# A change to a kernel

A Trainium2 kernel in Tile. Each change is traced through the code before it is run; then its result is given, and at the end why.

## The inputs

From the reference program:

~~~python
kernel_name = 'mk_gnn_resnorm_d1_gnn_r8_b42399'
_drawn_inputs = setup_inputs
def setup_inputs(seed: int=0):
    np.random.seed(seed)
    _w = jnp.asarray
    def _rec_inputs():
        import jax
        import jax.numpy as jnp
        _gk = jax.random.key(seed)
        x = -0.000202 + 1 * jax.random.normal(jax.random.fold_in(_gk, 1), (12500, 128), jnp.float32)
        _s = jax.random.randint(jax.random.fold_in(_gk, 2), (200000,), 0, 12500, jnp.int32)
        _d = jax.random.randint(jax.random.fold_in(_gk, 3), (200000,), 0, 12500, jnp.int32)
        _loop = jnp.arange(12500, dtype=jnp.int32)
        src = jnp.concatenate([_s, _d, _loop])
        dst = jnp.concatenate([_d, _s, _loop])
        _o = jnp.argsort(dst, stable=True)
        src = src[_o]
        dst = dst[_o]
        return (x, src, dst)
    x, src, dst = _rec_inputs()
    def _L0_gnn_setup():
        import jax, jax.numpy as jnp
        import numpy as np
        N_NODES = 6250
        N_EDGES = 100000
        IN_FEAT = 128
        OUT_FEAT = 128
        key = jax.random.key(seed)
        ks = jax.random.split(key, 9)
        s = 1.0 / np.sqrt(IN_FEAT)
        return {'x': jax.random.normal(ks[0], (N_NODES, IN_FEAT), dtype=jnp.float32), 'src': jax.random.randint(ks[1], (N_EDGES,), 0, N_NODES), 'dst': jax.random.randint(ks[2], (N_EDGES,), 0, N_NODES), 'W1': jax.random.uniform(ks[3], (IN_FEAT, OUT_FEAT), jnp.float32, -s, s), 'b1': jax.random.uniform(ks[4], (OUT_FEAT,), jnp.float32, -s, s), 'W2': jax.random.uniform(ks[5], (OUT_FEAT, 1), jnp.float32, -s, s), 'b2': jax.random.uniform(ks[6], (1,), jnp.float32, -s, s), 'W4': jax.random.uniform(ks[7], (IN_FEAT, OUT_FEAT), jnp.float32, -s, s), 'b4': jax.random.uniform(ks[8], (OUT_FEAT,), jnp.float32, -s, s)}
    _L0_gnn_all = _L0_gnn_setup()
    _L0_gnn_in = {k: v for k, v in _L0_gnn_all.items() if k in ('W1', 'b1', 'W2', 'b2', 'W4', 'b4')}
    del _L0_gnn_all
    return {'x': x, 'src': src, 'dst': dst, 'L0_gnn_W1': _L0_gnn_in['W1'], 'L0_gnn_b1': _L0_gnn_in['b1'], 'L0_gnn_W2': _L0_gnn_in['W2'], 'L0_gnn_b2': _L0_gnn_in['b2'], 'L0_gnn_W4': _L0_gnn_in['W4'], 'L0_gnn_b4': _L0_gnn_in['b4']}
def setup_inputs(seed=0):
    import zlib
    import numpy as np
    out = dict(_drawn_inputs(seed))
    spreads = {}
    factors = {'L0_gnn_b1': 26.638}
    for name, (base, spread) in spreads.items():
        noise = np.random.default_rng([zlib.crc32(name.encode()), seed]).standard_normal(out[name].shape)
        drawn = base * np.exp(spread * noise) if base else spread * noise
        out[name] = jnp.asarray(drawn.astype(out[name].dtype))
    for name, factor in factors.items():
        out[name] = (out[name] * factor).astype(out[name].dtype)
    return out
~~~

## The kernel

This version passes the check below. Parts that the changes do not touch are left out, as marked.

~~~python
from contextlib import ExitStack, contextmanager
import concourse.bass as bass
import concourse.tile as tile
from concourse import mybir
from concourse.bass import IndirectOffsetOnAxis, ds
from concourse.masks import make_identity
from concourse._compat import with_exitstack
F32 = mybir.dt.float32
BF16 = mybir.dt.bfloat16
F16 = mybir.dt.float16
I32 = mybir.dt.int32
U16 = mybir.dt.uint16
AF = mybir.ActivationFunctionType
OP = mybir.AluOpType
AX = mybir.AxisListType
SP = mybir.EngineType.SP
IN_ORDER = {mybir.EngineType.PE, mybir.EngineType.DVE, mybir.EngineType.Activation}
P = 128
# ... lines 19 to 28 stand in the diff
G = 4
TC = 8
TG = 7
NZ = 7
NW = 4
AHEAD = 4
LB = 5
NH = 8
NX = NH // 2
FIRST = P // K
# ... lines 39 to 45 stand in the diff
RG = 4
# ... lines 47 to 73 stand in the diff
@with_exitstack
def gnn_resnorm(
    ctx: ExitStack,
    tc: tile.TileContext,
    x: bass.AP,
    src: bass.AP,
    dst: bass.AP,
    W1: bass.AP,
# ... lines 82 to 86 left out
    out: bass.AP,
):
    nc = tc.nc
    N = x.shape[0]
    E = src.shape[0]
    E1 = PLAIN * BE
    NS = PLAIN - (E1 - E) // CE
    NF = PLAIN + (E - E1) // CE
# ... lines 95 to 101 stand in the diff
    chunks = [(n0, P, TC) for n0 in range(0, N - P * TC + 1, P * TC)]
    n0 = len(chunks) * P * TC
    while n0 < N:
        t = max(1, (N - n0) // P)
        p_ = min(P, (N - n0) // t)
        chunks.append((n0, p_, t))
        n0 += p_ * t
    const = ctx.enter_context(tc.tile_pool(name="const", bufs=1))
# ... lines 110 to 112 left out
    ep = ctx.enter_context(tc.tile_pool(name="edges", bufs=1))
    pp = ctx.enter_context(tc.tile_pool(name="placed", bufs=2))
    sets = [(s0, min(S2, NS - s0), min(S2, NF - s0)) for s0 in range(PLAIN, NS, S2)]
    placed = {0: (const.tile([P, K, PLAIN], I32, name="src0"),
                  const.tile([P, K, PLAIN], BF16, name="rel0"),
                  const.tile([P, K, PLAIN], BF16, name="off0"))}
# ... lines 119 to 126 left out
    def load(i):
        s0, n, full = sets[i]
        es = ep.tile([P, WL], I32, name="es")
        ed = ep.tile([P, WL], I32, name="ed")
        bb = ep.tile([P, 1], I32, name="bb")
        dp = ep.tile([P, 1], I32, name="dp")
# ... lines 133 to 144 left out
        with nc.allow_non_contiguous_dma(reason="each block's and each part's first dst"):
# ... lines 146 to 156 left out
    def early(n, dtype=F32):
        a = used_of[0]
        used_of[0] = a + -(-n // (2 if dtype == BF16 else 1))
        assert used_of[0] <= HR * HT * D
        t = tabs_flat[:, a:used_of[0]]
        return t if dtype == F32 else t.bitcast(dtype)
# ... lines 163 to 169 left out
        with nc.allow_non_contiguous_dma(reason="each part's first dst"):
# ... lines 171 to 180 left out
    wneg = wni[:, 0, :]
    ident = wni[:, 1, :]
    make_identity(nc, ident)
    away_i = const.tile([P, P], F32, name="away_i")
# ... lines 185 to 190 left out
    b4_r, w2_r = rows["b4_r"], rows["w2_r"]
    b2_c = const.tile([P, 1], F32, name="b2_c")
    nc.sync.dma_start(b2_c, bass.AP(tensor=b2.tensor, offset=b2.offset, ap=[[0, P], [1, 1]]))
# ... lines 194 to 197 left out
    iota_row = const.tile([P, P], F32, name="iota_row")
    nc.gpsimd.iota(iota_row, pattern=[[1, P]], base=0, channel_multiplier=0,
                   allow_small_or_imprecise_dtypes=True)
# ... lines 201 to 207 left out
    rest = early(D)
# ... lines 209 to 216 left out
        at = slice(i * HALF // 2, i * HALF // 2 + 1)
        nc.vector.tensor_copy(b4_t[at], t[at])
        nc.vector.memset(third[at], 1.0)
    eps_c = const.tile([P, 1], F32, name="eps_c")
    nc.vector.memset(eps_c, EPS)
    ones_r = const.tile([1, P], F32, name="ones_r")
    nc.vector.memset(ones_r, 1.0)
    cps = ctx.enter_context(tc.tile_pool(name="ps_c", bufs=1, space=bass.MemoryType.PSUM))
# ... lines 225 to 235 stand in the diff
    for i, t in enumerate(y2_buf):
        nc.vector.memset(t, 0.0)
        for h in range(SUB) if i < NY else (1,):
            nc.sync.dma_start(t[h * HALF + SW:h * HALF + SW + 1, :], b1.rearrange("(o d) -> o d", o=1))
    away = const.tile([P, 1], F32, name="away")
    mine = const.tile([P, 1], F32, name="mine")
    def constants():
# ... lines 243 to 248 stand in the diff
        nc.vector.tensor_scalar(mine, half, float(SW), None, op0=OP.is_lt)
        nc.vector.tensor_scalar(away, half, float(SW), -2.0, op0=OP.is_gt, op1=OP.mult)
        nc.vector.tensor_mul(half, half, mine)
        nc.vector.tensor_sub(away, away, half)
        nodes = const.tile([P, HT], F32, name="nodes")
        node_c = const.tile([P, 1], F32, name="node_c")
        nc.vector.tensor_scalar(node_c, iota_p, float(HT), None, op0=OP.mult)
# ... lines 256 to 277 stand in the diff
              for i in range(2)]
    us_buf = [xT_flat[:, 2 * G * P + i * TC * D:2 * G * P + (i + 1) * TC * D]
              .rearrange("p (t d) -> p t d", d=D) for i in range(2)]
    late_at = 2 * G * P + 2 * TC * D
    assert late_at + 2 * NS <= HX * HK
    hot_src = const.tile([P, NU, RG * HB * HS], F16, name="hot_src")
    hots = {}
    zbuf = [const.tile([P, K, ZW], F32, name=f"zbuf{i}") for i in range(NZ)]
    def pairs(s):
        return J if s < NF else JT
# ... lines 288 to 291 left out
    def own_of(s):
        if s < NH:
            t = zbuf[s // 2].rearrange("p k d -> p (k d)")[:, (s % 2) * K * AW:(s % 2 + 1) * K * AW]
            return t.rearrange("p (k d) -> p k d", d=AW)
        return ring(s)[:, :, D:D + AW]
    def rows_of(s):
        return own_of(s)[:, :, :D] if s < NH else ring(s)[:, :, :2 * D]
    for i in range(NH):
        nc.vector.memset(own_of(i)[:, :, D + 1:], 1.0)
    for i in range(NX, NZ):
        nc.vector.memset(zbuf[i][:, :, D + AW - 1:D + AW], 1.0)
    gathers = []
    table_steps = []
    paced = {}
# ... lines 306 to 311 stand in the diff
            waits = [(gathers[-1], mybir.DependencyClass.NoSync)] if gathers else []
            at = (s * K + k) * 4 * len(chunks) // (NH * K) - 6
            if s < NH and 0 <= at < len(table_steps):
                waits.append((table_steps[at], mybir.DependencyClass.Sync))
            if k == 0 and s in paced:
                waits.append((paced[s], mybir.DependencyClass.Sync))
            for other, kind in waits:
                tc.add_manual_dep(
# ... lines 320 to 340 left out
        pb = ps.tile([P, 2 * P * G], F32, name="px")[:, :c1 - c0]
# ... lines 342 to 374 left out
        pt = ps.tile([P, 2 * P * G], F32, name="px")[:, :n]
# ... lines 376 to 379 left out
    def place_first_dst(s0, m, ps, t):
# ... lines 381 to 386 left out
        r = turn_r.rearrange("p (k s) -> p k s", k=K)[:, :, :m]
        nc.vector.tensor_tensor(r, pt, spread_k(base_cs), op=OP.subtract)
        for j, t in ((1, r), (2, o)):
            nc.scalar.activation(placed[0][j][:, :, s0:s0 + m], t, AF.Copy)
        check(r, WB)
        check(o, SW)
    def place(i, scratch, es, ed, bb, dp):
# ... lines 394 to 405 stand in the diff
        v.tensor_sub(c[:, 2:3], dp, c[:, 2:3])
        v.tensor_sub(c[:, 3:4], nxt, d0)
        v.tensor_sub(c[:, 18:19], nxt, dp)
        b = bad[:, 12 + NB * i:12 + NB * (i + 1)]
        v.tensor_scalar(b[:, 0:1], c[:, 18:19], -float(SW - 1), None, op0=OP.add)
        v.tensor_scalar(b[:, 2:3], c[:, 2:3], -1.0, -float(NOT), op0=OP.mult, op1=OP.add)
        for r in rows:
            v.scalar_tensor_tensor(b[r, 3:4], c[r, 2:3], float(NOT - WB + 1), c[r, 18:19],
                                   op0=OP.add, op1=OP.add)
        yield "s"
# ... lines 416 to 422 stand in the diff
        v.tensor_scalar(es[:, HL:], ed[:, HL - 1:HL], float(N - 1), None, op0=OP.min)
        C = -(-HL // 2)
        for j in range(2):
            at = slice(j * C, min(j * C + C, HL))
            m = at.stop - at.start
            step = scratch()[:, :m]
            v.tensor_sub(step, ed[:, at.start + 1:at.stop + 1], ed[:, at])
            q = ep.tile([P, P * G], F32, name="eq")[:, :m]
# ... lines 431 to 440 left out
        yield "k"
        key = ep.tile([P, WL], F32, name="ed")
        g = key.bitcast(I32)
        v.tensor_scalar(g, es, HOT.bit_length() - 1, None, op0=OP.logical_shift_right)
        v.scalar_tensor_tensor(key, g, -float(AREA + HOT), es, op0=OP.mult, op1=OP.add)
        yield "k"
# ... lines 447 to 460 stand in the diff
                v.scalar_tensor_tensor(left, left, float((HR - r + 1) * AREA), left,
                                       op0=OP.is_lt, op1=OP.mult)
                yield "k"
            eight = tops[:, r, :]
            v.max(eight, left)
            v.tensor_scalar(eight, eight, float((HR - r) * AREA - 1), None, op0=OP.max)
            yield "k"
            v.match_replace(left, eight, left, TAKEN)
            yield "k"
        v.scalar_tensor_tensor(t, left, TAKEN / 2, t, op0=OP.is_ge, op1=OP.mult)
        free = ep.tile([P, WL], F32, name="ew")
        hs = free.bitcast(I32)[:, :2 * HKL].rearrange("p (a m) -> p a m", m=HKL)
        low, high = hs[:, 0, :], hs[:, 1, :]
        v.tensor_tensor(
            high.rearrange("p (r e) -> p r e", e=HE), tops,
            area_c.rearrange("p (r o) -> p r o", o=1).to_broadcast([P, HR, HE]), op=OP.subtract)
        hi = free.bitcast(F16)[:, -HKL:]
        hd = ep.tile([P, P * G], F32, name="eq").bitcast(BF16)
        x = HKL // HQ
# ... lines 480 to 489 stand in the diff
            v.tensor_scalar(near[:, :, h, :], high.rearrange("p (q x) -> p q x", x=x), c[:, 2:3],
                            float(NOT), op0=OP.add, op1=OP.add)
        yield "s"
        hrel = pp.tile([P, S2, HQ], BF16, name="hrel")
        pt = scratch()[:, :HQ * P].rearrange("p (q j) -> p q j", q=HQ)
        for q in range(HQ):
# ... lines 496 to 498 left out
        for at in (slice(h * S2, (h + 1) * S2) for h in range(LISTS)):
# ... lines 500 to 502 left out
        for h, at in enumerate(lists):
# ... lines 504 to 509 left out
        yield "s"
        w = ep.tile([P, WL], I32, name="ed")
        NC = 5
        C = -(-WL // NC)
        assert 3 * C <= WL - HKL // 2 and 3 * C + 2 <= P * G
        for j in range(NC):
# ... lines 516 to 522 stand in the diff
            v.tensor_scalar(mark, mark, -1.0, 1.0, op0=OP.mult, op1=OP.add)
            if j:
                v.tensor_copy(odd[:, :1], c[:, 5:6])
            else:
                v.memset(odd[:, :1], 0.0)
            v.tensor_tensor_scan(odd[:, 1:], mark, keep, c[:, 5:6] if j else 0.0,
                                 op0=OP.mult, op1=OP.add)
            v.tensor_copy(c[:, 5:6], odd[:, m:])
            v.scalar_tensor_tensor(mark, mark, 0.0, odd[:, :m], op0=OP.is_equal, op1=OP.mult,
                                   accum_out=c[:, 6 + j:7 + j])
            v.tensor_add(keep, keep, mark)
            v.scalar_tensor_tensor(w[:, at], t[:, at], float((2 * NOT - 1) * BIG), keep,
                                   op0=OP.min, op1=OP.mult)
            v.tensor_scalar(out_, keep, -1.0, 1.0, op0=OP.mult, op1=OP.add)
            v.tensor_tensor_scan(count, out_, most.to_broadcast([P, m]),
# ... lines 538 to 547 stand in the diff
        v.tensor_add(c[:, 16:17], c[:, 16:17], c[:, 4:5])
        v.tensor_add(c[:, 16:17], c[:, 16:17], c[:, 15:16])
        for r in rows:
            v.tensor_scalar(b[r, 1:2], c[r, 4:5], -1.0, float(WL - BL), op0=OP.mult, op1=OP.add)
# ... lines 552 to 571 stand in the diff
                        op0=OP.logical_shift_right, op1=OP.bitwise_and)
        to = to.rearrange("p (e h) -> p e h", h=2)
        off = ep.tile([P, P * G], F32, name="eq").bitcast(BF16)[:, :BPL]
        nc.scalar.activation(off, to[:, :, 0], AF.Identity, bias=c[:, 1:2])
        for h, at in enumerate(lists):
            nc.sync.dma_start(rows_d[:n, h * BPL:(h + 1) * BPL], off[at])
        yield "k"
        t = ep.tile([P, WL], F32, name="ew")
# ... lines 580 to 589 left out
        for e, to in ((ends, src_i), (t[:, :BL].rearrange("p (h e) -> p h e", h=2), rel)):
# ... lines 591 to 596 left out
            to = to.rearrange("p (h l k) s -> p h l k s", h=2, l=LISTS)
# ... lines 598 to 603 left out
    with tc.manual_schedule(engines={SP}), tc.tile_pool(name="work", bufs=2) as wp, tc.tile_pool(
        name="ps_y", bufs=2, space=bass.MemoryType.PSUM
    ) as ps_y, tc.tile_pool(
        name="ps_l", bufs=1, space=bass.MemoryType.PSUM
    ) as ps_l:
        parts, blocks = {}, {}
# ... lines 610 to 616 left out
        pz = ps_l.tile([P, P * G], F32, name="pz")
        turn_y = [0]
        def y_tile():
            turn_y[0] += 1
            if turn_y[0] % 3 == 0:
                return pz.rearrange("p (g d) -> p g d", d=D)
            return ps_y.tile([P, G, D], F32, name="y")
        def wide():
# ... lines 625 to 631 stand in the diff
        def table_chunk(c, xt):
            n0, np_, m = chunks[c]
            zt = zbuf[NX + c % 3][:, :, :2 * D]
            us = us_buf[c % 2]
            px = wide().rearrange("p (t e) -> p t e", e=P)
            for g0 in range(0, m, G):
                at = slice(g0, min(g0 + G, m))
# ... lines 639 to 642 left out
                xT = next_xT()
# ... lines 644 to 670 left out
        def load_block(b):
# ... lines 672 to 679 left out
            for h in range(SUB):
# ... lines 681 to 684 left out
                to = y2b if h and b * SUB >= PLAIN else x2
# ... lines 686 to 698 left out
        def window(b):
            d = blocks[b]
            pw = wide()
            nc.tensor.transpose(pw[:, :P], d["x2"], ident)
            nc.scalar.activation(xwT, pw[:, :P], AF.Copy)
            pw = wide()
# ... lines 705 to 708 left out
        def one_hot(s):
            b, h = divmod(s, SUB)
            if s < PLAIN:
                half = slice(h * HALF, (h + 1) * HALF)
                oh = oh_all[half, :BE]
                parts[s] = {"oh": oh}
                (_, _, off), i = set_of(s)
                for k0 in range(0, K, G):
                    pd = ps_l.tile([P, G, P], F32, name="pd")
                    pd = pd.rearrange("p k e -> p (k e)").bitcast(BF16)[:, :G * P]
                    for k in range(G):
                        nc.tensor.transpose(pd[:, k * P:(k + 1) * P],
                                            off[:, k0 + k, i:i + 1].to_broadcast([P, P]), ident_b)
                    gap = oh[:, k0 * P:(k0 + G) * P]
                    nc.scalar.activation(gap, pd[half], AF.Abs, scale=mine[half], bias=away[half])
                    nc.scalar.activation(gap, gap, AF.Relu, scale=-1.0, bias=1.0)
                return
            if h:
                return
            at = (b - PLAIN // SUB) % NO * RW
            oh = oh_all[:, at:at + RW]
            blocks[b]["oh"] = oh
            for i in range(SUB):
                parts[s + i] = {"oh": oh[i * HALF:(i + 1) * HALF]}
            nc.scalar.activation(oh, blocks[b]["to_all"], AF.Abs, scale=mine, bias=away)
            nc.scalar.activation(oh, oh, AF.Relu, scale=-1.0, bias=1.0)
        def y_of(s):
            b, h = divmod(s, SUB)
            return blocks[b]["y2b" if h else "y2"][h * HALF:(h + 1) * HALF, :]
        def spread_y(s):
            d = parts[s]
            d["y"] = []
            for k0 in range(0, K, J):
                y = y_tile() if s < PLAIN - 1 else ps_y.tile([P, G, D], F32, name="y")
                d["y"].append(y)
                if s < NH:
                    px = wide().rearrange("p (k e) -> p k e", e=P)
                    for j in range(J):
                        nc.tensor.transpose(px[:, j, :], rows_of(s)[:, k0 + j, :], ident)
                    xT = next_xT()
                    nc.scalar.activation(xT, px[:, :J, :], AF.Copy)
                else:
                    nc.tensor.matmul(y, away_i, rows_of(s)[:, k0:k0 + J, :D], start=True, stop=False)
                for j in range(J):
                    last = nc.tensor.matmul(y[:, j, :], d["oh"][:, (k0 + j) * P:(k0 + j + 1) * P],
                                     y_of(s), start=s < NH, stop=s >= NH and j == J - 1)
# ... lines 755 to 775 stand in the diff
            for k0 in range(0, K if s < PLAIN else J, J):
                ow = wp.tile([P, J, WB], F32, name="ow", bufs=4)
                nc.vector.tensor_tensor(
                    ow, iota_f.to_broadcast([P, J, WB]),
# ... lines 780 to 819 stand in the diff
        newest = [None]
        fetches = []
        for g, lead in enumerate(LEADS):
            for at in range(PLAIN - lead, NS, HB):
                fetches.append((max(at, PLAIN), g, min(at + HB, NS)))
        fetches.sort()
        fetches = [(*f, i) for i, f in enumerate(fetches)]
# ... lines 827 to 837 left out
        def hot_tiles(f):
# ... lines 839 to 841 left out
            for t in range(HT):
                nc.scalar.activation(of[:, t, :], hot_src[:, i % NU, :w], AF.Abs,
                                     bias=nodes[:, t:t + 1])
            nc.scalar.activation(of, of, AF.Relu, scale=-1.0, bias=1.0)
        def hot_products(f):
            i0, g, i1, i = f
            w = (i1 - i0) * EP
            of = of_buf.rearrange("p (t e) -> p t e", t=HT)[:, :, :w]
            of = of.rearrange("p t (m r e) -> p t r m e", r=RG, e=HE)
            pd = ps_l.tile([P, G, P], F32, name="pd").rearrange("p g e -> p (g e)")[:, :w]
            to = pd.rearrange("p (m r e) -> p r m e", r=RG, e=HE)
            for q in range(RG):
                for t in range(HT):
                    newest[0] = nc.tensor.matmul(to[:, q], tabs[:, g * RG + q, t, :], of[:, t, q],
                                                 start=t == 0, stop=t == HT - 1)
            return pd
        def hot_out(f, pd):
            i0, g, i1, i = f
            pd = pd.rearrange("p (m l e) -> p m l e", l=LISTS, e=RG * HE)
            to = xT_all.rearrange("p j (q l e) -> p j q l e", q=HQ, l=LISTS)
            q, x = divmod(g * RG * HE, HKL // HQ)
            a = i0
            while a < i1:
                j = (a - PLAIN) % HX
                m = min(i1 - a, HX - j)
                nc.scalar.activation(to[:, j:j + m, q, :, x:x + RG * HE], pd[:, a - i0:a - i0 + m], AF.Copy)
                a += m
        def tables():
            for r in range(0, HR, RG):
# ... lines 871 to 895 stand in the diff
                nc.vector.tensor_scalar(sh[:WB, :WB], lag[:WB, :WB], step_c[:WB, b:b + 1],
                                        None, op0=OP.is_equal)
                return
            nc.scalar.activation(sh[:WB, :WB], lag[:WB, :WB], AF.Abs, scale=-1.0, bias=step_c[:WB, b:b + 1])
            nc.scalar.activation(sh[:WB, :WB], sh[:WB, :WB], AF.Relu, scale=-1.0, bias=1.0)
        def products(to, terms, first, last):
            for i, (one, w) in enumerate(terms):
# ... lines 903 to 907 left out
        def add_up(s):
# ... lines 909 to 912 left out
            wx = own_of(s)
# ... lines 914 to 917 left out
        def add_part(s):
# ... lines 919 to 922 left out
            wx = own_of(s).rearrange("p (h k) d -> p k h d", h=2)
# ... lines 924 to 955 left out
        def normalize(b):
# ... lines 957 to 960 left out
            if not batch:
                batch.append((wp.tile([P, LB, 2], F32, name="mv"), []))
# ... lines 963 to 971 left out
            left = NK - 1 - b
# ... lines 973 to 1007 left out
        with after(done[1]):
            place_first_dst(0, FIRST, ps_l, dst_f)
            nodes, hot_c = constants()
# ... lines 1011 to 1024 left out
            with after(done[-1]):
                advance("ksm", 5)
        with after(done[7]):
            bases(FIRST, NS, ps_l)
# ... lines 1029 to 1036 stand in the diff
        with after(done[9]):
            window(0)
            for s in (0, 1):
                one_hot(s)
                if s == 0:
                    spread_y(0)
        opened = []
        rest_of = fetches[len(LEADS):]
# ... lines 1045 to 1051 stand in the diff
        cost = {"k": 0.85, "s": 3.5, "m": 2.5, "z": 0.0, "c": 0.0, None: 0.0}
        def spend(kinds, most=NS):
            while most and credit[0] > 0 and steps[0] is not None and steps[1] in kinds:
                credit[0] -= cost[steps[1]]
                advance(kinds)
                most -= 1
        def early_part(s):
# ... lines 1059 to 1061 left out
            credit[0] = min(credit[0] + 5.5, 5.5) if s < PLAIN - 5 else 200.0
            spend("k" if s < NH else "ksm")
            if s == PLAIN - 4:
                credit[0] = 200.0
                spend("ksmz")
                assert steps[0] is None
# ... lines 1068 to 1074 stand in the diff
                if b + 1 < W0:
                    window(b + 1)
                if b:
                    load_u(b - 1)
            gather(s + AHEAD)
            one_hot_w(s)
# ... lines 1081 to 1086 stand in the diff
                one_hot(s + 2)
            if s:
                add_up(s - 1)
            if h == 0 and b:
# ... lines 1091 to 1096 left out
            for f in due:
                hot_tiles(f)
                hot_out(f, hot_products(f))
            if tiled:
                opened.append((tiled[0], hot_products(tiled.pop())))
# ... lines 1102 to 1107 stand in the diff
            early_part(s)
        load_u(PLAIN // SUB - 1)
        add_up(PLAIN - 1)
        total(PLAIN // SUB - 1)
        finish(PLAIN // SUB - 1)
        own(PLAIN // SUB - 1)
        normalize(PLAIN // SUB - 1)
# ... lines 1115 to 1121 stand in the diff
                i, loaded = edges.pop(s)
# ... lines 1123 to 1159 stand in the diff
                own(b - 1)
            if h == 1:
                if s < NS:
# ... lines 1163 to 1170 stand in the diff
                part(s)
    bad_i = const.tile([P, 1], I32, name="bad_i")
    with tc.tile_pool(name="post_ps", bufs=1, space=bass.MemoryType.PSUM) as pps:
        one = const.tile([P, 1], F32, name="one")
        nc.vector.tensor_reduce(one, bad, AX.X, OP.max)
        pb = pps.tile([P, P], F32, name="pb2")
        nc.tensor.transpose(pb, one.to_broadcast([P, P]), ident)
# ... lines 1178 to 1182 left out
def any_dst(tc, x, out, src, dst, wneg, wts, b1, W2, b2_c, b4, b4_r, ident, iota_row, iota_p, eps_c):
    nc = tc.nc
    N = x.shape[0]
    E = src.shape[0]
    NT = -(-N // P)
    NF = N // P
    NR = (NT + 1) * P
# ... lines 1190 to 1192 left out
    with tc.tile_pool(name="g_dram", bufs=1, space=bass.MemoryType.DRAM) as dram:
        z = dram.tile([NR, 2 * D], F32, name="z")
        acc = dram.tile([NR, AW], F32, name="acc")
        with tc.tile_pool(name="g_pre", bufs=1) as ep:
            ZW = 3 * AW
# ... lines 1198 to 1200 left out
            for c in range(0, NR // P * AW, ZW):
                c1 = min(c + ZW, NR // P * AW)
# ... lines 1203 to 1206 left out
        with tc.tile_pool(name="g_tab", bufs=2) as tp, tc.tile_pool(
            name="g_tab_ps", bufs=2, space=bass.MemoryType.PSUM
        ) as tps:
            for t0, nt, n in groups:
# ... lines 1211 to 1217 left out
                for j in range(nt):
                    px = tps.tile([P, P], F32, name="gpx")
                    nc.tensor.transpose(px[:, :n], xs[:n, j, :], ident[:n, :n])
                    xT = tp.tile([P, P], F32, name="gxT")
# ... lines 1222 to 1226 left out
        with tc.tile_pool(name="gen1", bufs=1) as g1, tc.tile_pool(
            name="gen", bufs=2
        ) as gp, tc.tile_pool(name="gen_ps", bufs=2, space=bass.MemoryType.PSUM) as gps:
# ... lines 1230 to 1234 left out
            w2_r = g1.tile([P, D], F32, name="w2_r")
# ... lines 1236 to 1238 left out
            def block(e0, n_k, n_p):
# ... lines 1240 to 1248 left out
                for k, n in enumerate([n_p] * n_k):
                    zs = gp.tile([P, 2 * D], F32, name="gzs")
# ... lines 1251 to 1259 left out
                    lg = gp.tile([P, 1], F32, name="glg")
# ... lines 1261 to 1279 left out
                    nc.vector.scalar_tensor_tensor(
                        e[:n, :n], same[:n, :n], 1.0, lower[:n, :n], op0=OP.mult, op1=OP.mult,
                        accum_out=c[:n, 0:1])
# ... lines 1283 to 1285 left out
                    to = gp.tile([P, 1], I32, name="gto")
# ... lines 1287 to 1290 left out
            whole = E // BE * BE
# ... lines 1292 to 1297 left out
        with tc.tile_pool(name="g_fin", bufs=2) as fp, tc.tile_pool(
            name="g_fin_ps", bufs=2, space=bass.MemoryType.PSUM
        ) as fps:
            for t0, nt, n in groups:
                for j in range(nt):
# ... lines 1303 to 1307 left out
                    px = fps.tile([P, P], F32, name="fpx")
                    nc.tensor.transpose(px[:, :n], xs[:n], ident[:n, :n])
                    xT = fp.tile([P, P], F32, name="fxT")
# ... lines 1311 to 1334 left out
def kernel(**inputs):
# ... lines 1336 to 1340 left out
    for name in _INS:
        a = _np.ascontiguousarray(inputs[name])
        arrays[f"in_{name}_dram"] = a
        args.append(nc.dram_tensor(f"in_{name}_dram", a.shape, mybir.dt.from_np(a.dtype), kind="ExternalInput").ap())
    shape = tuple(inputs['x'].shape)
    args.append(nc.dram_tensor("out_0_dram", shape, F32, kind="ExternalOutput").ap())
# ... lines 1347 to 1350 left out
~~~

## The check

Each version is built for the chip and then run in the instruction-level simulator with its race detector on. The run must end, and the outputs must be finite and agree with the reference within bounds. A version can fail by a data race, a semaphore race, a deadlock, NaN or inf, wrong values, a read of memory that it has not written, or a refusal by the build. The simulator fills memory that was never written with NaN and refuses most reads of bytes that still belong to an earlier tile. Tile gives a tile its slot at its first write; tiles of one tag take their slots in the order in which the code first writes them, while other ready work may be reordered; a deadlock over slots is found when the kernel is built.

## Change 1, to the kernel above

~~~diff
--- before.py
+++ after.py
@@ -19,10 +19,11 @@
 D = 128
 K = 8
 J = K // 2
+KV = 4
 BE = K * P
 SUB = 2
-WB = 96
-SW = 48
+WB = 112
+SW = 56
 HALF = 64
 AW = 130
 ZW = 2 * AW
@@ -39,7 +40,7 @@
 MORE = 10
 PLAIN = FIRST + MORE
 HS = 16
-HR = 24
+HR = 32
 HT = 2
 HB = 8
 HX = HB + SUB
@@ -47,27 +48,25 @@
 HK = HR * HS
 HQ = HK // P
 HOT = P * HT
-LEADS = (0, 1, 2, 4, 5, 6)
+LEADS = (0, 1, 2, 3, 4, 5, 6, 7)
 NU = 3
 BP = J * P
 RW = BP + HK
 NO = 2
 NY = 3
 W0 = 4
-LAST = 121
 LISTS = 2
 S2 = P // LISTS
-CE = 1402
+CE = 1524
 HL = CE // LISTS
 WL = HL + 1
 BL = BE // LISTS
 BPL = BL // 2
 HE = HS // LISTS
 HKL = HR * HE
-PM = 53
-BIG = 1 << 16
-STEP = (PM + 1) * HOT
-AREA = SW * STEP
+BIG = 1 << 14
+AREA = (SW + 1) * HOT
+MOVES = 9
 TAKEN = -float(1 << 26)
 NOT = P
 EPS = 1e-5
@@ -95,7 +94,7 @@
     TAIL = E - E1 - (NF - PLAIN) * CE
     NK = NS // SUB
     JT = -(-TAIL // (2 * P))
-    assert HOT == 256 and PM == 53 and (HR + 1) * AREA < 1 << 24 and CE % LISTS == 0
+    assert HOT == 256 and (HR + 1) * AREA < 1 << 24 and CE % LISTS == 0 and N * HOT < 1 << 24
     assert N < BIG and HR * HOT <= N and len(LEADS) == HR // RG
     assert HK % P == 0 and HX % SUB == 0 and PLAIN % SUB == 0 and SW < HALF and SUB * HALF == P
     assert NS == NF + 1 and NS % SUB == 0 and TAIL <= BL and SUB == 2
@@ -225,11 +224,9 @@
     fix = cps.tile([P, 512], F32, name="fix")
     iota_f = fix[:, :WB].rearrange("p (o m) -> p o m", o=1)
     own_f = fix[:, WB:WB + D]
-    lgs = fix[:, WB + D:WB + D + 32].rearrange("p (i k) -> p i k", k=16)
+    w2_b = fix[:, WB + D:WB + 2 * D]
     gate = fix[:, 512 - 2 * K:].rearrange("p (i k) -> p i k", k=K)
-    w2_c = const.tile([P, 1], F32, name="w2_c")
-    with nc.allow_non_contiguous_dma(reason="a weight to a partition"):
-        nc.sync.dma_start(w2_c, bass.AP(tensor=W2.tensor, offset=W2.offset, ap=[[1, P], [1, 1]]))
+    w2_f = w2_r.rearrange("p (o m) -> p o m", o=1)
     oh_all = const.tile([P, NO * RW], F32, name="oh")
     assert BE <= NO * RW
     y2_buf = [const.tile([P, D], F32, name=f"y2{i}") for i in range(2 * NY)]
@@ -243,6 +240,7 @@
         nc.vector.tensor_copy(ident_b, ident)
         nc.vector.tensor_scalar_mul(wneg, wts[:, 0, :], -1.0)
         nc.scalar.activation(fix[:, :WB], iota_row[:, :WB], AF.Copy)
+        nc.scalar.activation(w2_b, w2_r, AF.Copy)
         half = const.tile([P, 1], F32, name="half")
         nc.vector.tensor_scalar(half, iota_p, float(HALF), -float(HALF), op0=OP.is_ge, op1=OP.mult)
         nc.vector.tensor_add(half, half, iota_p)
@@ -256,22 +254,14 @@
         nc.vector.tensor_scalar(nodes, iota_row[:, :HT], node_c, -1.0, op0=OP.add, op1=OP.mult)
         most = const.tile([P, 1], F32, name="most")
         nc.vector.memset(most, float(SW + HKL))
-        apart = const.tile([P, PM], F32, name="apart")
-        nc.vector.tensor_scalar(apart, iota_row[:, :PM], float(HOT), None, op0=OP.mult)
         area_c = const.tile([P, HR], F32, name="area_c")
         nc.vector.tensor_scalar(area_c, iota_row[:, :HR], -float(AREA), float(HR * AREA),
                                 op0=OP.mult, op1=OP.add)
-        return nodes, (apart, most, area_c)
-    stage = const.tile([P, NW * BE], F32, name="stage")
-    used_st = [0]
-    def staged(n):
-        a = used_st[0]
-        used_st[0] = a + n
-        assert used_st[0] <= NW * BE
-        return stage[:, a:a + n]
-    rT_buf = [staged(J * P) for _ in range(4)]
-    rTh = staged(HK)
-    wxh_buf = [staged(HQ * AW).rearrange("p (q c) -> p q c", c=AW) for _ in range(2)]
+        return nodes, (most, area_c)
+    wxh_buf = [const.tile([P, HQ, AW], F32, name=f"wxh{i}") for i in range(2)]
+    for t in wxh_buf:
+        nc.vector.memset(t[:, :, D + 1:], 1.0)
+    xt_buf = [early(BE) for _ in range(NW)]
     xT_all = const.tile([P, HX, HK], F32, name="xT")
     xT_flat = xT_all.rearrange("p j e -> p (j e)")
     xT_buf = [xT_flat[:, i * G * P:(i + 1) * G * P].rearrange("p (g e) -> p g e", e=P)
@@ -306,6 +296,13 @@
     def gather(s):
         (src_i, _, _), i = set_of(s)
         for k in slots(s):
+            if gathers:
+                rest = nc.gpsimd.engine_nop()
+                tc.add_manual_dep(
+                    rest.ins, gathers[-1].ins.name,
+                    mybir.DependencyInfo(mybir.DependencyClass.NoSync, mybir.DependencyReason.DATA),
+                    reason="between two gathers")
+                gathers.append(rest)
             ins = nc.gpsimd.indirect_dma_start(
                 out=rows_of(s)[:, k, :], out_offset=None, in_=z if s >= NH else x,
                 in_offset=IndirectOffsetOnAxis(ap=src_i[:, k, i:i + 1], axis=0))
@@ -394,12 +391,12 @@
         s0, n, full = sets[i]
         rows = [slice(0, P)] if full == S2 else [slice(h * S2, h * S2 + full) for h in range(LISTS)]
         lists = [slice(h * S2, h * S2 + n) for h in range(LISTS)]
-        apart, most, area_c = hot_c
+        most, area_c = hot_c
         v = nc.vector
         c = ep.tile([P, 24], F32, name="col")
         d0, nxt = ed[:, 0:1], ed[:, HL:]
         v.tensor_scalar(c[:, 0:1], dp, -float(BIG), float(NOT * BIG), op0=OP.mult, op1=OP.add)
-        v.tensor_scalar(c[:, 17:18], dp, -float(STEP), float(HR * AREA), op0=OP.mult, op1=OP.add)
+        v.tensor_scalar(c[:, 17:18], dp, -float(HOT), float(HR * AREA), op0=OP.mult, op1=OP.add)
         v.tensor_scalar(c[:, 1:2], dp, -float(N - SW), 0.0, op0=OP.add, op1=OP.max)
         v.tensor_scalar(c[:, 1:2], c[:, 1:2], -float(NOT), None, op0=OP.add)
         v.tensor_scalar(c[:, 2:3], bb, float(N - WB), float(NOT), op0=OP.min, op1=OP.add)
@@ -416,7 +413,7 @@
         t = ep.tile([P, WL], F32, name="et")
         nc.scalar.activation(t[:, :HL], ed[:, :HL], AF.Identity, scale=float(BIG), bias=c[:, 0:1])
         left = ep.tile([P, WL], F32, name="ew")
-        nc.scalar.activation(left[:, :HL], ed[:, :HL], AF.Identity, scale=float(STEP), bias=c[:, 17:18])
+        nc.scalar.activation(left[:, :HL], ed[:, :HL], AF.Identity, scale=float(HOT), bias=c[:, 17:18])
         v.memset(left[:, HL:], 0.0)
         loop = float((NOT - 1) * BIG)
         v.tensor_scalar(t[:, HL:], t[:, HL - 1:HL], -loop, None, op0=OP.add)
@@ -447,14 +444,6 @@
         v.tensor_add(left, left, key)
         v.scalar_tensor_tensor(left, t, float(NOT * BIG), left, op0=OP.is_ge, op1=OP.mult)
         yield "k"
-        whole = WL // PM * PM
-        v.tensor_tensor(
-            left[:, :whole].rearrange("p (a m) -> p a m", m=PM),
-            left[:, :whole].rearrange("p (a m) -> p a m", m=PM),
-            apart.rearrange("p (o m) -> p o m", o=1).to_broadcast([P, WL // PM, PM]), op=OP.add)
-        if whole < WL:
-            v.tensor_add(left[:, whole:], left[:, whole:], apart[:, :WL - whole])
-        yield "k"
         tops = ep.tile([P, WL], F32, name="ed")[:, :HKL].rearrange("p (r e) -> p r e", e=HE)
         for r in range(HR):
             if r:
@@ -480,10 +469,8 @@
         near, far = hd[:, :HK].rearrange("p (q l x) -> p q l x", q=HQ, l=LISTS), hd[:, HK:HK + HKL]
         v.tensor_scalar(low, high, HOT - 1, None, op0=OP.bitwise_and)
         v.tensor_copy(hi, low)
-        v.tensor_scalar(high, high, HOT.bit_length(), (1 << 13) - 1,
+        v.tensor_scalar(high, high, HOT.bit_length() - 1, 2 * NOT - 1,
                         op0=OP.logical_shift_right, op1=OP.bitwise_and)
-        v.tensor_scalar(high, high, float(-(-(1 << 16) // ((PM + 1) // 2))), None, op0=OP.mult)
-        v.tensor_scalar(high, high, 16, None, op0=OP.logical_shift_right)
         v.tensor_scalar(low, high, float(SW), 0.0, op0=OP.is_ge, op1=OP.add, accum_out=c[:, 15:16])
         v.tensor_scalar(far, high, c[:, 1:2], float(NOT), op0=OP.add, op1=OP.add)
         for h in range(LISTS):
@@ -516,7 +503,7 @@
             at = slice(j * C, min(j * C + C, WL))
             m = at.stop - at.start
             pw = scratch()[:, :P * G]
-            odd, count, far_on = pw[:, :m + 1], pw[:, C + 1:C + 1 + m], pw[:, 2 * C + 1:2 * C + 1 + m]
+            odd, count = pw[:, :m + 1], pw[:, C + 1:C + 1 + m]
             keep, out_, mark = (free[:, k * C:k * C + m] for k in range(3))
             v.tensor_scalar(keep, t[:, at], float(NOT * BIG), None, op0=OP.is_ge)
             v.scalar_tensor_tensor(mark, t[:, at], float(BIG), keep, op0=OP.is_ge, op1=OP.add)
@@ -538,10 +525,8 @@
                                  c[:, 4:5] if j else 0.0, op0=OP.add, op1=OP.min)
             v.tensor_copy(c[:, 4:5], count[:, m - 1:])
             move = out_.bitcast(I32)
-            v.tensor_mul(far_on, count, keep)
-            v.tensor_scalar(keep, far_on, float(LAST), None, op0=OP.is_ge)
-            v.scalar_tensor_tensor(move, keep, -float(P + LAST), far_on, op0=OP.mult, op1=OP.add)
-            v.scalar_tensor_tensor(w[:, at], move, 24, w[:, at], op0=OP.logical_shift_left,
+            v.tensor_mul(move, count, keep)
+            v.scalar_tensor_tensor(w[:, at], move, 31 - MOVES, w[:, at], op0=OP.logical_shift_left,
                                    op1=OP.bitwise_or)
             yield "s" if j < NC - 1 else "m"
         v.tensor_reduce(c[:, 16:17], c[:, 6:6 + NC], AX.X, OP.add)
@@ -552,20 +537,21 @@
             v.tensor_sub(b[r, 10:11], c[r, 16:17], c[r, 3:4])
             v.tensor_scalar(b[r, 10:11], b[r, 10:11], -float(HKL + 1), None, op0=OP.add)
             v.tensor_scalar(b[r, 11:12], b[r, 10:11], -1.0, None, op0=OP.mult)
-        assert SW + HKL < 2 * LAST and LAST < P - 1 and WL <= 2 * P * G
+        assert SW + HKL < 1 << MOVES and BIG * 2 * NOT << MOVES == 1 << 31 and WL <= 2 * P * G
         C = -(-WL // 2)
-        for r, m in enumerate([1 << r for r in range(7)] + [LAST]):
-            u = ep.tile([P, WL], I32, name="et" if r % 2 else "ew")
+        for r in range(MOVES):
+            m = 1 << r
+            u = ep.tile([P, WL], I32, name="ew" if r % 2 else "et")
             for c0 in range(0, WL, C):
                 c1 = min(c0 + C, WL)
                 a = max(c0, m)
                 bit = scratch().bitcast(I32)[:, :c1 - c0]
-                v.tensor_scalar(bit, w[:, c0:c1], 7 - r, 31,
+                v.tensor_scalar(bit, w[:, c0:c1], MOVES - r, 31,
                                 op0=OP.logical_shift_left, op1=OP.arith_shift_right)
                 v.scalar_tensor_tensor(u[:, c0:c1], bit, -1, w[:, c0:c1],
                                        op0=OP.bitwise_xor, op1=OP.bitwise_and)
                 v.copy_predicated(u[:, a - m:c1 - m].bitcast(F32), bit[:, a - c0:], w[:, a:c1].bitcast(F32))
-            yield "m" if r < 7 else "z"
+            yield "m" if r < MOVES - 1 else "z"
             w = u
         to = ep.tile([P, WL], I32, name="ed")[:, :BL]
         v.tensor_scalar(to, w[:, :BL], BIG.bit_length() - 1, 2 * NOT - 1,
@@ -625,7 +611,7 @@
             return ps_l.tile([P, 2 * P * G], F32, name="px")
         def table_load(c):
             n0, np_, m = chunks[c]
-            xt = stage[:, c % NW * BE:(c % NW + 1) * BE].rearrange("p (t d) -> p t d", d=D)
+            xt = xt_buf[c % NW].rearrange("p (t d) -> p t d", d=D)
             nc.scalar.dma_start(
                 xt[:np_, :m, :], x[n0:n0 + np_ * m, :].rearrange("(p t) d -> p t d", t=m))
             return xt
@@ -755,21 +741,6 @@
                     if s < NH:
                         last = nc.tensor.matmul(y[:, j, :], xT[:, j, :], wneg, start=False, stop=True)
             return last
-        turned = [0]
-        def differ(s):
-            d = parts[s]
-            d["r"] = []
-            for k0 in range(0, K, J):
-                y = ps_y.tile([P, G, D], F32, name="y")
-                nc.tensor.matmul(y.rearrange("p k e -> p (k e)"), y_of(s), d["oh"][:, :BP],
-                                 start=True, stop=False)
-                for j in range(J):
-                    newest[0] = nc.tensor.matmul(y[:, j, :], rows_of(s)[:, k0 + j, :D], away_i,
-                                                 start=False, stop=j == J - 1)
-                r = rT_buf[turned[0] % len(rT_buf)]
-                turned[0] += 1
-                d["r"].append(r)
-                nc.scalar.activation(r, y.rearrange("p k e -> p (k e)"), AF.Relu)
         def one_hot_w(s):
             (_, rel, _), i = set_of(s)
             parts[s]["ow"] = []
@@ -780,40 +751,45 @@
                     rel[:, k0:k0 + J, i:i + 1].to_broadcast([P, J, WB]), op=OP.is_equal)
                 parts[s]["ow"].append(ow)
         def logits(s):
+            zs = rows_of(s)
             lg = parts[s]["lg"] = wp.tile([P, K, 1], F32, name="lg")
-            for i, h in enumerate(parts[s]["y"]):
-                w2 = w2_r.rearrange("p (o d) -> p o d", o=1).to_broadcast([P, J, D])
-                nc.vector.scalar_tensor_tensor(h, h, 0.0, w2, op0=OP.max, op1=OP.mult)
-                nc.vector.tensor_reduce(lg[:, i * J:(i + 1) * J, 0], h, AX.X, OP.add)
-        def lg_of(s):
-            return lgs[:, s % 2].rearrange("p (k o) -> p k o", o=1)
-        def total_up(s):
-            lg = lg_of(s)
-            for k in range(K + HQ):
-                r = parts[s]["r"][k // J][:, k % J * P:(k % J + 1) * P] if k < K else rTh[:, (k - K) * P:(k - K + 1) * P]
-                newest[0] = nc.tensor.matmul(lg[:, k, :], r, w2_c, start=True, stop=True)
+            y = parts[s]["y"]
+            if s < PLAIN:
+                for i, h in enumerate(y):
+                    w2 = w2_r.rearrange("p (o d) -> p o d", o=1).to_broadcast([P, J, D])
+                    nc.vector.scalar_tensor_tensor(h, h, 0.0, w2, op0=OP.max, op1=OP.mult)
+                    nc.vector.tensor_reduce(lg[:, i * J:(i + 1) * J, 0], h, AX.X, OP.add)
+                return
+            h = zs[:, :, :D]
+            half = h.rearrange("p (i k) d -> p i k d", i=2)
+            yy = y[0].rearrange("p (o k) d -> p o k d", o=1)
+            nc.vector.tensor_sub(half, yy.to_broadcast([P, 2, J, D]), half)
+            w2 = w2_b.rearrange("p (o d) -> p o d", o=1)
+            nc.vector.scalar_tensor_tensor(h, h, 0.0, w2.to_broadcast([P, K, D]), op0=OP.max, op1=OP.mult)
+            nc.vector.tensor_reduce(lg[:, :, 0], h, AX.X, OP.add)
         def open_gate(s):
-            nc.scalar.activation(gate[:, s % 2], lg_of(s)[:, :K, 0], AF.Sigmoid, bias=b2_c)
-        def open_hot(s):
-            wx = parts[s]["wxh"] = wxh_buf[s % len(wxh_buf)]
-            nc.scalar.activation(wx[:, :, D:D + 1], lg_of(s)[:, K:K + HQ], AF.Sigmoid, bias=b2_c)
+            nc.scalar.activation(gate[:, s % 2], parts[s]["lg"][:, :, 0], AF.Sigmoid, bias=b2_c)
         def gate_sums(s):
             wx = own_of(s)
             if NH + NZ - NX <= s < NH + NZ:
                 nc.vector.memset(wx[:, :, D + 1:], 1.0)
-            lg = parts[s]["lg"] if s < PLAIN else lg_of(s)[:, :K]
-            nc.scalar.activation(wx[:, :, D:D + 1], lg, AF.Sigmoid, bias=b2_c)
+            nc.scalar.activation(wx[:, :, D:D + 1], parts[s]["lg"], AF.Sigmoid, bias=b2_c)
             if s >= PLAIN:
                 (_, rel, _), i = set_of(s)
                 nc.scalar.activation(wx[:, J:, D + 1:], rel[:, J:, i:i + 1], AF.Copy)
+        def scale_rows(s, tiles):
+            wx = own_of(s)
+            for k in tiles:
+                nc.scalar.activation(wx[:, k, :D], wx[:, k, :D], AF.Copy, scale=wx[:, k, D:D + 1])
         def weigh(s):
-            wx = own_of(s)
             if s < PLAIN:
-                for k in range(K):
-                    nc.scalar.activation(wx[:, k, :D], wx[:, k, :D], AF.Copy, scale=wx[:, k, D:D + 1])
+                scale_rows(s, range(K))
                 return
-            w = gate[:, s % 2].rearrange("p (k e) -> p k e", e=1)
-            nc.vector.tensor_tensor(wx[:, :, :D], wx[:, :, :D], w.to_broadcast([P, K, D]), op=OP.mult)
+            w = gate[:, s % 2].rearrange("p (k e) -> p k e", e=1)[:, :KV]
+            wx = own_of(s)[:, :KV, :D]
+            nc.vector.tensor_tensor(wx, wx, w.to_broadcast([P, KV, D]), op=OP.mult)
+        def weigh_rest(s):
+            scale_rows(s, range(KV, K))
         def hot_set(s):
             s0 = PLAIN + (s - PLAIN) // S2 * S2
             return hots[s0], s - s0
@@ -871,25 +847,48 @@
                 nc.sync.dma_start(
                     tabs[:, r:r + RG], x[r * HOT:(r + RG) * HOT, :].rearrange(
                         "(r p t) d -> p r t d", p=P, t=HT))
-        def hot_rows(s):
-            px = parts[s]["px"] = wide()
-            xT = xT_all[:, (s - PLAIN) % HX, :]
-            nc.tensor.matmul(px[:, :HK], wneg, xT, start=True, stop=False)
-            nc.tensor.matmul(px[:, :HK], y_of(s), parts[s]["oh"][:, BP:], start=False, stop=True)
+        def hot_y(s, q):
+            return parts[s]["px"][:, q * P:(q + 1) * P]
+        def hot_x(s, q):
+            return parts[s]["px"][:, P * G + q * P:P * G + (q + 1) * P]
+        def products_ahead(s, t):
+            if t < NS:
+                y = ps_y.tile([P, G, D], F32, name="y")
+                parts[t]["y"] = [y]
+            if s < NS:
+                parts[s]["px"] = wide()
+                xT = xT_all[:, (s - PLAIN) % HX, :]
+                for q in range(HQ):
+                    nc.tensor.matmul(hot_x(s, q), xT[:, q * P:(q + 1) * P], ident, start=q == 0,
+                                     stop=False, is_transpose=True, skip_group_check=True)
+                for q in range(HQ):
+                    nc.tensor.matmul(hot_y(s, q), xT[:, q * P:(q + 1) * P], wneg, start=q == 0,
+                                     stop=False, skip_group_check=True)
+            for q in range(max(HQ, J)):
+                if s < NS and q < HQ:
+                    newest[0] = nc.tensor.matmul(
+                        hot_y(s, q), parts[s]["oh"][:, BP + q * P:BP + (q + 1) * P], y_of(s),
+                        start=False, stop=True, skip_group_check=True)
+                if t < NS and q < pairs(t):
+                    newest[0] = nc.tensor.matmul(y[:, q, :], parts[t]["oh"][:, q * P:(q + 1) * P], y_of(t),
+                                                 start=True, stop=True)
+        def hot_logits(s):
+            lg = wp.tile([P, HQ, 1], F32, name="lgh")
             for q in range(HQ):
-                newest[0] = nc.tensor.matmul(px[:, HK + q * P:HK + (q + 1) * P], xT[:, q * P:(q + 1) * P],
-                                             ident, start=True, stop=True)
-            nc.vector.tensor_scalar(rTh, px[:, :HK], 0.0, None, op0=OP.max)
-        def hot_one_hot(s):
+                h = wp.tile([P, D], F32, name="hh", bufs=1)
+                nc.vector.scalar_tensor_tensor(
+                    h, hot_y(s, q), 0.0, w2_r, op0=OP.max, op1=OP.mult, accum_out=lg[:, q, :])
+            wx = parts[s]["wxh"] = wxh_buf[s % len(wxh_buf)]
+            nc.scalar.activation(wx[:, :, D:D + 1], lg, AF.Sigmoid, bias=b2_c)
+        def hot_weights(s):
+            wx = parts[s]["wxh"]
+            for q in range(HQ):
+                nc.scalar.activation(wx[:, q, :D], hot_x(s, q), AF.Copy, scale=wx[:, q, D:D + 1])
             (_, hrel, _), j = hot_set(s)
             owh = parts[s]["owh"] = wp.tile([P, HQ, WB], F32, name="owh")
             nc.vector.tensor_tensor(
                 owh, iota_f.to_broadcast([P, HQ, WB]),
                 hrel[:, j, :].rearrange("p (q o) -> p q o", o=1).to_broadcast([P, HQ, WB]), op=OP.is_equal)
-        def hot_weigh(s):
-            wx = parts[s]["wxh"]
-            xr = parts[s]["px"][:, HK:HK + HQ * P].rearrange("p (q d) -> p q d", d=D)
-            nc.vector.tensor_tensor(wx[:, :, :D], xr, wx[:, :, D:D + 1].to_broadcast([P, HQ, D]), op=OP.mult)
         def shift(b):
             sh = blocks[b]["sh"] = wp.tile([P, WB], F32, name="sh")
             if b * SUB < PLAIN:
@@ -1029,8 +1028,6 @@
             check_bases()
             place_first_src(FIRST, MORE, ps_l, src_g)
             place_first_dst(FIRST, MORE, ps_l, dst_g)
-        for t in wxh_buf:
-            nc.vector.memset(t[:, :, D + 1:], 1.0)
         where[0] = wide
         turns = {max(s0 - S2 - 2 * AHEAD, PLAIN): i for i, (s0, _, _) in enumerate(sets) if i}
         edges = {}
@@ -1045,7 +1042,7 @@
         tiled = []
         def fetch_step(s):
             for f in rest_of:
-                if f[0] - 3 == s:
+                if f[0] - 4 == s:
                     hot_tiles(f)
                     tiled.append(f)
         credit = [0.0]
@@ -1068,7 +1065,7 @@
                 credit[0] = 0.0
             now = 2 * (s - (PLAIN - 9))
             due = fetches[now:now + 2] if 0 <= now < len(LEADS) else []
-            for f in due + [f for f in rest_of if max(f[0] - 6, PLAIN - 3) == s]:
+            for f in due + [f for f in rest_of if max(f[0] - 8, PLAIN - 3) == s]:
                 hot_load(f)
             if h == 0:
                 fetch(b + 2)
@@ -1081,6 +1078,9 @@
             logits(s)
             if s + 1 < PLAIN:
                 spread_y(s + 1)
+            else:
+                products_ahead(NS, PLAIN)
+                products_ahead(PLAIN, PLAIN + 1)
             gate_sums(s)
             weigh(s)
             if s + 2 < PLAIN:
@@ -1102,6 +1102,9 @@
             if opened:
                 hot_out(*opened.pop())
             fetch_step(s)
+            if s == PLAIN - 1 and tiled:
+                f = tiled.pop()
+                opened.append((f, hot_products(f)))
             if s + 2 >= PLAIN:
                 one_hot(PLAIN + 2 * h)
         for s in range(PLAIN):
@@ -1115,7 +1118,7 @@
         where[0] = lambda: pz
         def part(s):
             b, h = divmod(s, SUB)
-            credit[0] = min(credit[0] + 2.4, 5.0)
+            credit[0] = min(credit[0] + 3.0, 6.0)
             if s in turns:
                 edges[s + 3] = turns[s], load(turns[s])
             if s in edges:
@@ -1123,37 +1126,39 @@
                 assert steps[0] is None
                 steps[:] = place(i, lambda: where[0](), *loaded), "k"
             for f in rest_of:
-                if f[0] - 6 == s:
+                if f[0] - 8 == s:
                     hot_load(f)
             if h == 0:
                 fetch(b + 2)
                 if b - 1 in blocks and "u" not in blocks[b - 1]:
                     load_u(b - 1)
             ended = PLAIN // SUB <= b - 1 < NK
-            if tiled:
-                f = tiled.pop()
-                hot_out(f, hot_products(f))
+            if opened:
+                hot_out(*opened.pop())
             advance("c")
+            fetch_step(s)
+            if h == 1 and s + 3 < NS:
+                one_hot(s + 3)
             if s < NS:
-                one_hot_w(s)
-                hot_one_hot(s)
-                differ(s)
+                logits(s)
+            if PLAIN + AHEAD <= s + 3 < NS:
                 if s >= PLAIN + 4:
                     paced[s + 3] = newest[0]
-                hot_rows(s)
-            if PLAIN + AHEAD <= s + 3 < NS:
                 gather(s + 3)
             if PLAIN <= s - 1 < NS:
                 add_part(s - 1)
-            fetch_step(s)
-            spend("ksmz", 2)
+            if tiled:
+                f = tiled.pop()
+                opened.append((f, hot_products(f)))
             if s < NS:
-                total_up(s)
-                open_hot(s)
                 open_gate(s)
-                hot_weigh(s)
+                hot_logits(s)
                 weigh(s)
+                hot_weights(s)
                 gate_sums(s)
+                one_hot_w(s)
+                weigh_rest(s)
+                products_ahead(s + 1, s + 2)
             if h == 0 and ended:
                 total(b - 1)
                 finish(b - 1)
@@ -1163,8 +1168,6 @@
                     shift(b)
                 if ended:
                     normalize(b - 1)
-                if s + 3 < NS:
-                    one_hot(s + 3)
             spend("ksmz")
         with tc.manual_schedule(engines=IN_ORDER):
             for s in range(PLAIN, NS + 2):
~~~

### Trace

1. Hunks in order.
   - Constants: WB 112, SW 56, HR 32, eight LEADS, CE 1524, MOVES 9, BIG 1<<14. `NU = 3` stays as context.
   - The `fix` bank: `lgs` becomes `w2_b`; `w2_c` goes. `constants()` loses `apart`.
   - `stage` goes. `wxh_buf` gets its own tiles, and `xt_buf` comes from `early`.
   - `gather` gains a Pool nop.
   - `place`: key scale, hot decode, move bits, et/ew turns.
   - `differ`, `total_up` and `hot_rows` are replaced by `products_ahead`, a new `logits`, `hot_logits` and `hot_weights`, on tags y, px, lgh, hh.
   - Fetch timing: load 8 parts ahead (was 6), tile 4 ahead (was 3).
   - `part` is reordered.

2. Sizes. FIRST = 128/8 = 16, PLAIN = 26, E = 412500, E1 = 26624, E − E1 = 385876. 253·1524 = 385572, so TAIL = 304, NF = 279, NS = 280, JT = 2. NS is even, TAIL ≤ 512 and N = 12500 < 16384. HR·HOT = 8192 ≤ N, len(LEADS) = 8 = 32/4, HK = 512, HQ = 4. N·256 = 3.2M < 2^24 and 33·14592 = 481536 < 2^24. The visible asserts hold.

3. Move bits: does the word overflow? t takes 14 + 8 bits and the move starts at bit 31 − 9 = 22. SW + HKL = 56 + 256 = 312 < 512. Round r shifts left by 9 − r, which brings bit 22 + r to the sign. Round 8 writes "et"; round 0 also uses "et", whose old t was last read in the scan. The words fit and the turns alternate.

4. Hot decode: AREA is now 57·256, and `area_c` removes the row base. `high` is then rel·256 + low, so a shift by 8 with mask 255 gives rel. `apart` is gone together with its consumer. In the scan, C = 153 and 3C + 2 = 461 ≤ 512, so the scratch fits pz.

5. PSUM layout and operands. `w2_b` occupies columns 240–367 of `fix` and `gate` starts at 496, so they are disjoint. `constants()` writes `w2_b`. `tensor_sub` takes one PSUM input (y) and one SBUF input; the next op takes SBUF h with PSUM `w2_b`; `hot_logits` takes PSUM with SBUF `w2_r`. The Trainium skill's PSUM page allows one PSUM tensor input per VectorE instruction, so each is legal.

6. `products_ahead`: do the starts clobber sums? hot_y is bank 0 of px and hot_x is bank 1. At q = 0 start clears the bank's bits; q = 1..3 find clear bits and overwrite. The y_of matmul with start=False then finds set bits and adds. The y products go to another bank. By the PSUM page's written-bit rule the sums are right.

7. oh ring: at odd s `one_hot(s + 3)` writes the slot of s's own block. hot_y of s was issued in part s − 1, and products_ahead(s+1, s+2) uses the other slot. At s = 25 the oh of 26 was issued at s = 24, after spread_y(25). Closed by emission order.

8. y slots: y(s+2) takes the slot of y(s), whose reader logits(s) is earlier in the part. px of s+1 follows hot_weights(s). Whether left-out lines take px between parts 25 and 26 is not printed.

9. Tail: for t = 279, pairs is 2, so `q < pairs(t)` writes y[:, 0:2] only, while logits reads all four groups through `yy.to_broadcast([P, 2, J, D])`. Do columns 256–511 of that tile hold an earlier y? Yes: nothing printed writes them in this tile. If ownership is kept byte by byte, this read would be refused; if the whole slot passes to the tile at its first write, the bytes are finite old values for unused slots. This stays a risk.

10. Fetch list. Lead g starts at 26 − lead and steps by 8. The first eight entries are clipped to 26. The remainder is 27 (lead 7), 28, 29, 30, 31, 32, 33, 34 and so on: one per part, with i = 8, 9, 10, ...

11. hot_src slots: `hot_tiles` reads `hot_src[:, i % NU, :w]` with NU = 3. Is each slot read before it is loaded again? In the plain phase the loads satisfy `max(f[0] - 8, PLAIN - 3) == s`. At s = 23 that holds for f[0] = 27, 28, 29, 30, 31, so i = 8 to 12, slots 2, 0, 1, 2, 0. All five loads are issued before `fetch_step(23)`, which tiles f[0] = 27 (27 − 4 = 23), i = 8, slot 2. Slot 2 already has i = 11 on top. The body of hot_load is left out, but the slot it must fill is the one hot_tiles reads, and nothing between copies it.

12. Middle trip: f[0] = 100 (i = 81, slot 0) loads at part 92 and is tiled in part 96. i = 84, also slot 0, has f[0] = 103 and loads at part 95. The loop `if f[0] - 8 == s` precedes the tiling by a whole part, so hot_tiles(81) reads the rows of 84. Four later loads occur within the span, counting the one at 96, so three slots cannot hold them.

13. The same count on the old version: leads 0, 1, 2, 4, 5, 6 give groups of three starts followed by a gap. A load at p is tiled at p + 3 and the load of i + 3 comes at p + 4. Three slots suffice there, so the fault comes from the new spacing and the filled gaps.

14. Kind of failure: both loads and the read name one tile, so Tile orders the overwrite and the read; no race arises. The bytes are written and finite. The one-hot `of` therefore selects other parts' hot sources, and hot_out places wrong rows into xT. Nearly every hot fetch after the first eight is affected, which alters about 250 parts' gates and sums. The printed checks for the fallback test bases and counts, not these rows.

15. xT ring: hot_out at part s fills s+3..s+10 while s+1 and s+2 remain, exactly HX = 10. Closed. `xt_buf` takes 4096 of the 8192 early columns; the remaining users are left out, as is the full SBUF sum. The Pool nop only carries NoSync order on its own queue.

16. Weighing: the hot_src overwrite is certain on every schedule, since the emission order fixes it, and it gives finite wrong output. The tail read of step 9 could stop the run sooner, but depends on how ownership of the y slot is kept. The forecast is wrong values from the three-slot ring, with the unwritten y columns as the second candidate.

Verdict before the run: it gives wrong values (chance of passing: 8 in 100).

### Result

The version read memory that it had not written, or went out of bounds.

~~~text
RuntimeError: Attempt to read data for psum tensor y_36299 (id: 1111) accessed memory that's potentially conflicting with
  - y_36145 (line 856, id: 1106)
~~~

## Trying a fix

Step 9: y_36299 is the tail tile of part 279, y_36145 (line 856) its slot's earlier holder. The repair tried here writes all J groups, on finite `oh` columns. Steps 11 and 12 found a separate fault in the fetches; loading six parts ahead cures it without space.

~~~diff
--- before.py
+++ after.py
@@ -870,5 +870,5 @@
                         hot_y(s, q), parts[s]["oh"][:, BP + q * P:BP + (q + 1) * P], y_of(s),
                         start=False, stop=True, skip_group_check=True)
-                if t < NS and q < pairs(t):
+                if t < NS and q < J:
                     newest[0] = nc.tensor.matmul(y[:, q, :], parts[t]["oh"][:, q * P:(q + 1) * P], y_of(t),
                                                  start=True, stop=True)
@@ -1066,5 +1066,5 @@
             now = 2 * (s - (PLAIN - 9))
             due = fetches[now:now + 2] if 0 <= now < len(LEADS) else []
-            for f in due + [f for f in rest_of if max(f[0] - 8, PLAIN - 3) == s]:
+            for f in due + [f for f in rest_of if max(f[0] - 6, PLAIN - 3) == s]:
                 hot_load(f)
             if h == 0:
@@ -1127,5 +1127,5 @@
                 steps[:] = place(i, lambda: where[0](), *loaded), "k"
             for f in rest_of:
-                if f[0] - 8 == s:
+                if f[0] - 6 == s:
                     hot_load(f)
             if h == 0:
~~~

All 512 columns of every y tile are now written before `logits`; the removed `differ` multiplied the full `oh[:, :BP]` for the tail too. A load at part p is tiled at p + 2, after at most three loads, so `NU = 3` holds. No space is added. Open: equal keys in `match_replace` now that `apart` is gone, and left-out users of `px`. Passing is likelier than not. Chance of passing: 77 in 100.

The patched version passed the check.

The run confirms that writing all J groups cures the refused read; it was not run on a chip. The message names no part: that the tile is part 279's follows from `pairs(t)`, which is below `J` only there. If the left-out `add_part` does not use the last two groups of that part, the two added products change no result and serve only to give the read written bytes. No run tested the two fetch lines alone, so the wrong values of steps 11 to 14 remain unshown. They rest on the left-out `hot_load`. The patch gives up two of the eight parts of load lead. "A load at part p is tiled at p + 2" fails for starts 27 and 28: loaded at part 23, tiled at 23 and 24.

## Why change 1 failed

The rule that decides step 9 is the check's own: most reads of bytes that still belong to an earlier tile are refused, finite or not. Before the change, the first matmul of `differ` wrote the whole tile from `d["oh"][:, :BP]`.

On a chip the PSUM page says unwritten bytes keep old, readable data. Whether those groups' results are used depends on `add_part`, whose body is not printed, so harm is unclear.

The trace in hindsight. Step 9 found the place and the numbers, then left the outcome to "if ownership is kept byte by byte", allowing that the whole slot might pass to the new tile at its first write. The check's own text refuses most reads of bytes that still belong to an earlier tile, and steps 8 and 9 already had an earlier y tile in those columns. That all but closed the question as a refusal.

Step 16 then called the `hot_src` overwrite "certain on every schedule", though it rests on a body that is not printed, and ranked that wrong-value fault first. Wrong values are compared after the run ends, while a refused read stops it.

The second fault, steps 11 to 14, recounts correctly: a load at p, tiling at p + 4, and the load of i + 3 at p + 3 into the same one of three slots. `hot_load` is left out, so the overwritten slot is likely rather than shown, and no run had that spacing with the tail read cured. The patched version loads six parts ahead, which three slots can hold.

To carry over. When a full-tile PSUM write is replaced by per-group writes under a count such as `pairs(t)`, compare the groups written for the last, short part with the groups its reader covers. Most reads that cover a gap in a reused slot are refused by the check even if the old values are finite.
